# A change to a kernel

A Trainium2 kernel in raw Bass. Each change is traced through the code before it is run; then its result is given, and at the end why.

## The inputs

From the reference program:

~~~python
kernel_name = 'mk_adj_preln_d1_adj_r2_481446'
_drawn_inputs = setup_inputs
def setup_inputs(seed: int=0):
    np.random.seed(seed)
    _w = jnp.asarray
    def _rec_inputs():
        import jax
        import jax.numpy as jnp
        _gk = jax.random.key(seed)
        x = 7.22e-05 + 1 * jax.random.normal(jax.random.fold_in(_gk, 1), (64, 128, 1024), jnp.float32)
        _a = jax.random.bernoulli(jax.random.fold_in(_gk, 2), 0.125, (128, 128))
        _a = jnp.logical_or(_a, jnp.swapaxes(_a, -1, -2))
        _a = jnp.logical_or(_a, jnp.eye(128, dtype=bool))
        _af = _a.astype(jnp.float32)
        _af = _af * jax.random.uniform(jax.random.fold_in(_gk, 3), (128, 128), jnp.float32, 0.05, 0.27663)
        adj = _af
        return (x, adj)
    x, adj = _rec_inputs()
    def _L0_gnn_setup():
        import jax, jax.numpy as jnp
        import numpy as np
        N, B, T = (1024, 16, 128)
        key = jax.random.key(seed)
        k1, k2, k3, k4 = jax.random.split(key, 4)
        x = jax.random.normal(k1, (B, T, N), dtype=jnp.float32)
        weight = jax.random.normal(k2, (T, T), dtype=jnp.float32) * (1.0 / np.sqrt(T))
        bias = jax.random.normal(k3, (T,), dtype=jnp.float32) * 0.01
        u = jax.random.uniform(k4, (N * N, 2), dtype=jnp.float32, minval=1e-06, maxval=1.0 - 1e-06)
        gumbel = -jnp.log(-jnp.log(u))
        return {'x': x, 'weight': weight, 'bias': bias, 'gumbel': gumbel}
    _L0_gnn_all = _L0_gnn_setup()
    _L0_gnn_in = {k: v for k, v in _L0_gnn_all.items() if k in ('bias', 'gumbel')}
    del _L0_gnn_all
    return {'x': x, 'adj': adj, 'L0_gnn_bias': _L0_gnn_in['bias'], 'L0_gnn_gumbel': _L0_gnn_in['gumbel']}
def setup_inputs(seed=0):
    import zlib
    import numpy as np
    out = dict(_drawn_inputs(seed))
    spreads = {}
    factors = {'L0_gnn_bias': 8.0, 'L0_gnn_gumbel': 3.781}
    for name, (base, spread) in spreads.items():
        noise = np.random.default_rng([zlib.crc32(name.encode()), seed]).standard_normal(out[name].shape)
        drawn = base * np.exp(spread * noise) if base else spread * noise
        out[name] = jnp.asarray(drawn.astype(out[name].dtype))
    for name, factor in factors.items():
        out[name] = (out[name] * factor).astype(out[name].dtype)
    return out
~~~

## The kernel

This version passes the check below. Lines that stand in the diff are not repeated here, as marked.

~~~python
from contextlib import ExitStack
import concourse.bass as bass
from concourse import mybir
ALU = mybir.AluOpType
ACT = mybir.ActivationFunctionType
F32 = mybir.dt.float32
# ... lines 7 to 18 stand in the diff
    S = N // P
    H = N // 2
    G = 4
    RING = 4
    STEPS = B // G // RING
    CHUNKS_STEP = S // STEPS
    XB = 4
    assert T == P and B % (G * RING) == 0 and S % STEPS == 0 and CHUNKS_STEP == 2 and B % XB == 0
    x_btn = x.rearrange("b t n -> t b n")
    out_btn = out.rearrange("b t n -> t b n")
    gumbel_rows = gumbel.rearrange("(c p n) k -> p c n k", p=P, n=N)
    bias_col = bias.rearrange("(t a) -> t a", a=1)
    with ExitStack() as ctx:
        top = [16512]
        def place(offset, name, shape, dtype):
            return nc.alloc_sbuf_tensor_at(name, shape, dtype, offset=offset)
        def region(size):
            start = top[0]
            top[0] += size
            return start
        def keep(name, shape, dtype=F32):
            size = 1
            for s in shape[1:]:
                size *= s
            return place(region(-(-size * (2 if dtype in (BF16, F16) else 4) // 32) * 32), name, shape, dtype)
        def sem(name):
            return ctx.enter_context(nc.semaphore(name))
        ROW = 4 * N
# ... lines 47 to 69 stand in the diff
        col_a = keep("col_a", [P, S])
        col_b = keep("col_b", [P, S])
# ... lines 72 to 77 stand in the diff
        self_common = keep("self_common", [P, S])
        all_common = keep("all_common", [P, S])
        max_common = keep("max_common", [P, 1])
        inv_max = keep("inv_max", [P, 1])
        a = region(RING * G * ROW)
        x1 = place(a, "x1", [P, RING, G, N], F32)
        W_hi = place(a, "W_hi", [P, S, N], F32R)
        W_lo = place(a + S * ROW, "W_lo", [P, S, N], F32R)
        b_ = region(S * ROW)
        noise = place(b_, "noise", [P, S, N], F32)
        y = place(b_, "y", [P, N], F32)
# ... lines 89 to 109 stand in the diff
        ps = ctx.enter_context(nc.psum_tensor("ps", [P, 4, N], F32))
        SUM, COLS, ROWS, Y = 0, 1, 2, 3
        consts_ready = sem("consts_ready")
        consts_zero = sem("consts_zero")
# ... lines 114 to 131 stand in the diff
        sumsq_done = sem("sumsq_done")
        col_v_ready = sem("col_v_ready")
        col_sqrt_ready = sem("col_sqrt_ready")
        col_step = sem("col_step")
        diag_ready = sem("diag_ready")
        row_done = sem("row_done")
        feats_ready = sem("feats_ready")
# ... lines 139 to 154 stand in the diff
        x2_in = [sem(f"x2_in{k}") for k in range(XB)]
        h_ready = sem("h_ready")
        h_hi_ready = sem("h_hi_ready")
        h_lo_ready = sem("h_lo_ready")
        y_done = sem("y_done")
        y_ready = sem("y_ready")
        y_hi_ready = sem("y_hi_ready")
        y_lo_ready = sem("y_lo_ready")
        agg_done = sem("agg_done")
        scaled_ready = sem("scaled_ready")
        result_ready = sem("result_ready")
        result_stored = [sem(f"result_stored{k}") for k in range(2)]
        def rows(t):
            return t.rearrange("p (c n) -> p c n", n=P)
# ... lines 169 to 192 stand in the diff
                sp.wait_ge(result_ready, b + 1)
                sp.dma_start(out_btn[:, ds(b, 1), :], result[:, parity:parity + 1]).then_inc(result_stored[parity], 16)
            with sp.Fori(0, B // XB - 1) as i:
                b = i * XB
                for k in range(XB):
                    store(b + k, k % 2)
                    sp.dma_start(x2[:, k:k + 1], x_btn[:, ds(b + k + XB, 1), :]).then_inc(x2_in[k], 16)
            for k in range(XB):
                store(B - XB + k, k % 2)
            for k in range(2):
                sp.wait_ge(result_stored[k], 16 * (B // 2 + 1))
        @block.gpsimd
        def _(pool):
            pool.memset(ident[:], 0.0).then_inc(consts_zero, 1)
            pool.memset(ones[:], 1.0).then_inc(consts_ready, 1)
            pool.memset(zeros[:], 0.0).then_inc(consts_ready, 1)
            pool.wait_ge(consts_zero, 1)
            pool.affine_select(out=ident[:], in_=ident[:], compare_op=ALU.not_equal, fill=1.0, base=0,
# ... lines 211 to 242 stand in the diff
            with pool.Fori(0, B // XB - 1) as i:
                b = i * XB + 3
                for k in range(XB):
                    low_h(b + k + 1)
                    low_y(b + k, (3 + k) % 2)
# ... lines 248 to 287 stand in the diff
                act.copy(h_hi[:], h[:]).then_inc(h_hi_ready, 1)
            def high_y(b, parity):
                act.wait_ge(y_ready, b + 1)
# ... lines 291 to 304 stand in the diff
                    high_h(b, k, i)
                    high_y(b - 1, (k + 1) % 2)
            high_y(B - 1, (B - 1) % 2)
        @block.vector
        def _(dve):
            def refine(v, root, inv, tmp, out_, sem_, n0):
                dve.reciprocal(inv, root).then_inc(sem_, 1)
                dve.wait_ge(sem_, n0 + 1)
                dve.tensor_tensor(tmp[0], inv, inv, ALU.mult).then_inc(sem_, 1)
                dve.wait_ge(sem_, n0 + 2)
                dve.tensor_tensor(tmp[1], tmp[0], v, ALU.mult).then_inc(sem_, 1)
                dve.wait_ge(sem_, n0 + 3)
                dve.tensor_scalar(tmp[2], tmp[1], -0.5, 1.5, ALU.mult, ALU.add).then_inc(sem_, 1)
# ... lines 318 to 348 stand in the diff
            dve.wait_ge(avg_ready, 1)
            dve.tensor_tensor(feats[:], avg[:], ps[:, ROWS], ALU.mult).then_inc(feats_ready, 1)
            dve.wait_ge(noise_made, S)
            for s in range(S):
# ... lines 353 to 389 stand in the diff
                if not (isinstance(b, int) and b == 0):
                    dve.wait_ge(y_hi_ready, b)
                    dve.wait_ge(y_lo_ready, b)
# ... lines 393 to 399 stand in the diff
                                         in1=x2[:, slot], op0=ALU.add, op1=ALU.add).then_inc(result_ready, 1)
# ... lines 401 to 409 stand in the diff
                    b = i * XB + k
                    scale_y(b)
                    finish(b - 1, (k + 1) % 2, (k - 1) % XB, 16 * (i * 2 + (k - 1) // 2 + 1))
# ... lines 413 to 431 stand in the diff
                mm = pe.matmul(ps[:, COLS, s:s + 1], avg_sq[:, s * P:s * P + P], ones[:, 0:1], start=True, stop=True)
            mm.then_inc(sumsq_done, 1)
            def spread_diag(n):
                pe.wait_ge(diag_ready, n)
                for half in range(2):
                    mm = pe.matmul(ps[:, ROWS, half * H:half * H + H], ones[:],
                                   diag[:, half * (S // 2):(half + 1) * (S // 2), :], start=True, stop=True)
                mm.then_inc(row_done, 1)
            spread_diag(1)
            pe.wait_ge(feats_ready, 1)
            for s in range(S):
                if s >= 2:
                    pe.wait_ge(adj_ready, s - 1)
                for half in range(2):
                    mm = pe.matmul(ps[:, s % 2, half * H:half * H + H], feats[:, s * P:s * P + P],
                                   feats[:, half * H:half * H + H], start=True, stop=True)
                mm.then_inc(sim_done, 1)
# ... lines 449 to 472 stand in the diff
                                       nmask[:, c, half * H:half * H + H], start=(c == 0), stop=(c == S - 1))
                mm.then_inc(common_done, 1)
            def project(b):
                pe.wait_ge(h_hi_ready, b + 1)
                pe.wait_ge(h_lo_ready, b + 1)
                if not (isinstance(b, int) and b == 0):
                    pe.wait_ge(y_ready, b)
                for s in range(S):
                    node = slice(s * P, s * P + P)
                    pe.matmul(ps[:, Y, node], h_hi[:, node], w_hi[:], start=True, stop=False)
# ... lines 483 to 517 stand in the diff
                    project(b + k + 1)
                    aggregate(b + k, (1 + k) % 2)
            aggregate(B - 1, (B - 1) % 2)
_INS = ['x', 'adj', 'L0_gnn_bias', 'L0_gnn_gumbel']
_OUTS = [((64, 128, 1024), 'float32')]
def kernel(**inputs):
    import numpy as _np
    import concourse.bacc as _bacc
    from concourse import mybir as _mybir
    from concourse.bass_utils import run_bass_kernel_spmd as _run
    nc = _bacc.Bacc("TRN2", target_bir_lowering=False, num_devices=1)
    arrays, args = {}, []
    for name in _INS:
        a = _np.ascontiguousarray(inputs[name])
        arrays[f"in_{name}_dram"] = a
        args.append(nc.dram_tensor(f"in_{name}_dram", a.shape, _mybir.dt.from_np(a.dtype), kind="ExternalInput").ap())
    for i, (shape, dtype) in enumerate(_OUTS):
        dt = _mybir.dt.from_np(_np.dtype(dtype))
        args.append(nc.dram_tensor(f"out_{i}_dram", shape, dt, kind="ExternalOutput").ap())
    gnn_program(nc, *args)
    r = _run(nc, [arrays], core_ids=[0])
    got = tuple(r.results[0][f"out_{i}_dram"] for i in range(len(_OUTS)))
    return got[0]
~~~

## The check

Each version is built for the chip and then run in the instruction-level simulator with its race detector on. The run must end, and the outputs must be finite and agree with the reference within bounds. A version can fail by a data race, a semaphore race, a deadlock, NaN or inf, wrong values, a read of memory that it has not written, or a refusal by the build. The simulator fills memory that was never written with NaN and refuses most reads of bytes that still belong to an earlier tile.

## Change 1, to the kernel above

~~~diff
--- before.py
+++ after.py
@@ -7,12 +7,17 @@
 F32R = mybir.dt.float32r
 BF16 = mybir.dt.bfloat16
 F16 = mybir.dt.float16
+I32 = mybir.dt.int32
 AX_X = mybir.AxisListType.X
 RMAX = bass.bass_isa.ReduceOp.max
 ds = bass.ds
 EPS = 1e-5
 NORM_MIN = 1e-12
 DEG_MIN = 1e-6
+H_SCALE = 1024.0
+W_TOP = 2.0 ** 14
+W_MIN = 1e-30
+EXPONENT = 0x7F800000
 def gnn_program(nc, x, weight, bias, gumbel, out):
     B, T, N = x.shape
     P = 128
@@ -47,23 +52,30 @@
         ident = keep("ident", [P, P])
         ident_bf = keep("ident_bf", [P, P], BF16)
         ones = keep("ones", [P, P])
-        ones_r = keep("ones_r", [P, 2], F32R)
         zeros = keep("zeros", [P, H])
         w_in = keep("w_in", [P, P])
-        w_hi = keep("w_hi", [P, P], F32R)
-        w_lo = keep("w_lo", [P, P], F32R)
+        w_cols = keep("w_cols", [P, P])
+        w_hi = keep("w_hi", [P, P], F16)
+        w_lo = keep("w_lo", [P, P], F16)
+        w_max = keep("w_max", [P, 1])
+        w_pow = keep("w_pow", [P, 1])
+        w_pow_inv = keep("w_pow_inv", [P, 1])
+        unscale = keep("unscale", [P, 1])
         bias_sb = keep("bias_sb", [P, 1])
-        halves = keep("halves", [P, G, 2, 6])
-        mean_var = keep("mean_var", [P, G, 2])
+        halves = keep("halves", [P, 2, G, 2, 6])
+        mean_var = keep("mean_var", [P, 2, G, 2])
+        waiting = keep("waiting", [P, 1])
+        c_eps, c_neg, c_half, c_three = (keep(f"c_{n}", [P, G]) for n in ("eps", "neg", "half", "three"))
         var_eps = keep("var_eps", [P, G])
-        waiting = keep("waiting", [P, 1])
+        var_half = keep("var_half", [P, G])
+        neg_mean = keep("neg_mean", [P, G])
         stdev = keep("stdev", [P, G])
         inv0 = keep("inv0", [P, G])
         newton_a = keep("newton_a", [P, G])
         newton_b = keep("newton_b", [P, G])
         newton_c = keep("newton_c", [P, G])
-        rstd = keep("rstd", [P, B])
-        shift = keep("shift", [P, B])
+        affine = keep("affine", [P, 2, 2, G])
+        norms = keep("norms", [P, B // G, 2, G])
         col_v = keep("col_v", [P, S])
         col_sqrt = keep("col_sqrt", [P, S])
         col_inv = keep("col_inv", [P, S])
@@ -72,6 +84,7 @@
         col_c = keep("col_c", [P, S])
         inv_norm = keep("inv_norm", [P, S])
         degree = keep("degree", [P, S])
+        degree_n = keep("degree_n", [P, S])
         has_edge = keep("has_edge", [P, S])
         dinv = keep("dinv", [P, S])
         dinv_out = keep("dinv_out", [P, S])
@@ -89,21 +102,25 @@
         y_hi = place(b_ + ROW, "y_hi", [P, 2, N], F32R)
         y_lo = place(b_ + 3 * ROW, "y_lo", [P, 2, N], F32R)
         scaled = place(b_ + 5 * ROW, "scaled", [P, 2, N], F32)
+        adj_t = place(b_ + 4 * ROW, "adj_t", [P, S, N], BF16)
         c_ = region(4 * ROW)
         pairs = place(c_, "pairs", [P, 2, N, 2], F32)
         square = place(c_, "square", [P, 2, N], F32)
-        edges_common = place(c_ + 2 * ROW, "edges_common", [P, 2, N], F16)
+        weights = place(c_ + 2 * ROW, "weights", [P, 2, N], F32)
         adj = place(region(S * N * 2), "adj", [P, S, N], BF16)
         nmask = place(region(S * N * 2), "nmask", [P, S, N], BF16)
         x2 = place(region(XB * ROW), "x2", [P, XB, N], F32)
-        h = place(region(ROW), "h", [P, N], F32)
-        h_hi = place(region(ROW), "h_hi", [P, N], F32R)
-        h_lo = place(region(ROW), "h_lo", [P, N], F32R)
+        hs = region(ROW)
+        share = place(hs, "share", [P, N], F32)
+        h = place(hs, "h", [P, N], F32)
+        h_hi = place(region(ROW // 2), "h_hi", [P, N], F16)
+        h_lo = place(region(ROW // 2), "h_lo", [P, N], F16)
         g_ = region(4 * ROW)
         avg = place(g_, "avg", [P, N], F32)
         avg_sq = place(g_ + ROW, "avg_sq", [P, N], F32)
         feats = place(g_ + 2 * ROW, "feats", [P, N], F32)
         result = place(g_, "result", [P, 2, N], F32)
+        products = place(g_ + 2 * ROW, "products", [P, N], F32)
         dinv_row = place(g_ + 2 * ROW, "dinv_row", [P, N], F32)
         diag = place(g_ + 3 * ROW, "diag", [P, S, P], F32)
         assert top[0] <= nc.sbuf_usable_end
@@ -114,18 +131,24 @@
         params_in = sem("params_in")
         w_hi_ready = sem("w_hi_ready")
         w_lo_ready = sem("w_lo_ready")
-        ones_r_ready = sem("ones_r_ready")
-        x1_in = [sem(f"x1_in{k}") for k in range(RING)]
+        w_turned = sem("w_turned")
+        w_pow_step = sem("w_pow_step")
+        w_cols_ready = sem("w_cols_ready")
+        share_zero = sem("share_zero")
+        x1_in = [[sem(f"x1_in{k}_{pair}") for pair in range(2)] for k in range(RING)]
         pairs_in = [sem(f"pairs_in{k}") for k in range(2)]
         noise_made = sem("noise_made")
         halves_ready = sem("halves_ready")
         mean_var_ready = sem("mean_var_ready")
         var_eps_ready = sem("var_eps_ready")
         stdev_ready = sem("stdev_ready")
+        inv0_ready = sem("inv0_ready")
         newton_step = sem("newton_step")
-        norm_ready = sem("norm_ready")
+        affine_ready = sem("affine_ready")
+        norms_ready = sem("norms_ready")
         h1_ready = sem("h1_ready")
-        h1_summed = sem("h1_summed")
+        pair_summed = sem("pair_summed")
+        share_summed = sem("share_summed")
         sum_done = sem("sum_done")
         avg_ready = sem("avg_ready")
         avg_sq_ready = sem("avg_sq_ready")
@@ -139,16 +162,17 @@
         sim_done = sem("sim_done")
         adj_ready = sem("adj_ready")
         sym_done = sem("sym_done")
-        nmask_act = sem("nmask_act")
-        nmask_dve = sem("nmask_dve")
+        adj_t_ready = sem("adj_t_ready")
+        nmask_offdiag = sem("nmask_offdiag")
+        nmask_ready = sem("nmask_ready")
         common_done = sem("common_done")
         self_ready = sem("self_ready")
-        edges_all = sem("edges_all")
-        edges_ready = sem("edges_ready")
+        square_all = sem("square_all")
         square_ready = sem("square_ready")
+        degree_ready = sem("degree_ready")
+        weights_ready = sem("weights_ready")
         W_hi_ready = sem("W_hi_ready")
         W_lo_ready = sem("W_lo_ready")
-        deg_done = sem("deg_done")
         max_ready = sem("max_ready")
         dinv_ready = sem("dinv_ready")
         dinv_row_ready = sem("dinv_row_ready")
@@ -169,24 +193,27 @@
         block = ctx.enter_context(nc.Block())
         @block.sync
         def _(sp):
-            def load_group(j, k):
-                sp.dma_start(x1[:, k], x_btn[:, ds((j * RING + k) * G, G), :]).then_inc(x1_in[k], 16)
-            def load_pairs(j, k):
-                sp.dma_start(pairs[:, k], gumbel_rows[:, j * 2 + k]).then_inc(pairs_in[k], 16)
+            def load_pair(j, k, pair):
+                sp.dma_start(x1[:, k, 2 * pair:2 * pair + 2],
+                             x_btn[:, ds((j * RING + k) * G + 2 * pair, 2), :]).then_inc(x1_in[k][pair], 16)
             for k in range(RING):
-                load_group(0, k)
+                for pair in range(2):
+                    load_pair(0, k, pair)
                 if k == 0:
                     sp.dma_start(w_in[:], weight).then_inc(params_in, 16)
                     sp.dma_start(bias_sb[:], bias_col).then_inc(params_in, 16)
-                if k % 2:
-                    load_pairs(0, k // 2)
             with sp.Fori(1, STEPS) as j:
                 for k in range(RING):
-                    sp.wait_ge(h1_summed, (j - 1) * RING + k + 1)
-                    load_group(j, k)
-                    if k % 2:
-                        sp.wait_ge(noise_made, (j - 1) * 2 + k // 2 + 1)
-                        load_pairs(j, k // 2)
+                    g = (j - 1) * RING + k
+                    for pair in range(2):
+                        sp.wait_ge(pair_summed, 2 * g + pair + 1)
+                        if pair == 0:
+                            sp.wait_ge(share_summed, g + 1)
+                        load_pair(j, k, pair)
+            for c in range(S):
+                if c >= 2:
+                    sp.wait_ge(noise_made, c - 1)
+                sp.dma_start(pairs[:, c % 2], gumbel_rows[:, c]).then_inc(pairs_in[c % 2], 16)
             for k in range(XB):
                 sp.dma_start(x2[:, k], x_btn[:, k]).then_inc(x2_in[k], 16)
             def store(b, parity):
@@ -211,32 +238,56 @@
                                pattern=[[-1, P]], channel_multiplier=1).then_inc(consts_ready, 1)
             pool.wait_ge(consts_ready, 3)
             pool.tensor_copy(ident_bf[:], ident[:]).then_inc(consts_ready, 1)
-            pool.wait_ge(params_in, 32)
-            pool.wait_ge(w_hi_ready, 1)
-            pool.tensor_tensor(w_lo[:], w_in[:], w_hi[:].bitcast(F32), ALU.subtract).then_inc(w_lo_ready, 1)
+            for tile, value in ((c_eps, EPS), (c_neg, -1.0), (c_half, H_SCALE / 2), (c_three, 1.5 * H_SCALE)):
+                pool.memset(tile[:], value).then_inc(consts_ready, 1)
+            pool.memset(share[:], 0.0).then_inc(share_zero, 1)
+            pool.wait_ge(consts_ready, 8)
+            pool.wait_ge(share_zero, 1)
             with pool.Fori(0, STEPS) as j:
-                for k in range(2):
-                    pool.wait_ge(pairs_in[k], 16 * (j + 1))
-                    pool.tensor_tensor(noise[:, ds(j * 2 + k, 1), :], pairs[:, k:k + 1, :, 1], pairs[:, k:k + 1, :, 0],
-                                       ALU.subtract).then_inc(noise_made, 1)
+                for k in range(RING):
+                    g = j * RING + k
+                    mean, var = (mean_var[:, k % 2, :, n] for n in range(2))
+                    scale, shift = (affine[:, k % 2, n] for n in range(2))
+                    pool.wait_ge(mean_var_ready, (g + 1) * G)
+                    pool.tensor_tensor(var_eps[:], var, c_eps[:], ALU.add).then_inc(var_eps_ready, 1)
+                    pool.tensor_tensor(neg_mean[:], mean, c_neg[:], ALU.mult).then_inc(newton_step, 1)
+                    pool.wait_ge(var_eps_ready, g + 1)
+                    pool.tensor_tensor(var_half[:], var_eps[:], c_half[:], ALU.mult).then_inc(newton_step, 1)
+                    pool.wait_ge(inv0_ready, g + 1)
+                    pool.tensor_tensor(newton_a[:], inv0[:], inv0[:], ALU.mult).then_inc(newton_step, 1)
+                    pool.wait_ge(newton_step, 6 * g + 3)
+                    pool.tensor_tensor(newton_b[:], newton_a[:], var_half[:], ALU.mult).then_inc(newton_step, 1)
+                    pool.wait_ge(newton_step, 6 * g + 4)
+                    pool.tensor_tensor(newton_c[:], c_three[:], newton_b[:], ALU.subtract).then_inc(newton_step, 1)
+                    pool.wait_ge(newton_step, 6 * g + 5)
+                    pool.tensor_tensor(scale, newton_c[:], inv0[:], ALU.mult).then_inc(newton_step, 1)
+                    pool.wait_ge(newton_step, 6 * g + 6)
+                    pool.tensor_tensor(shift, neg_mean[:], scale, ALU.mult).then_inc(affine_ready, 1)
+                    pool.wait_ge(h1_ready, g * G + 1)
+                    pool.tensor_tensor(share[:], share[:], x1[:, k, 0], ALU.add).then_inc(share_summed, 1)
+            for c in range(S):
+                pool.wait_ge(pairs_in[c % 2], 16 * (c // 2 + 1))
+                pool.tensor_tensor(noise[:, c], pairs[:, c % 2, :, 1], pairs[:, c % 2, :, 0],
+                                   ALU.subtract).then_inc(noise_made, 1)
             def low_h(b):
                 pool.wait_ge(h_hi_ready, b + 1)
                 if not (isinstance(b, int) and b == 0):
                     pool.wait_ge(y_done, b)
-                pool.tensor_tensor(h_lo[:], h[:], h_hi[:].bitcast(F32), ALU.subtract).then_inc(h_lo_ready, 1)
+                pool.tensor_tensor(h_lo[:], h[:], h_hi[:], ALU.subtract).then_inc(h_lo_ready, 1)
             def low_y(b, parity):
                 pool.wait_ge(y_hi_ready, b + 1)
                 if not (isinstance(b, int) and b < 2):
                     pool.wait_ge(agg_done, b - 1)
                 pool.tensor_tensor(y_lo[:, parity], y[:], y_hi[:, parity].bitcast(F32),
                                    ALU.subtract).then_inc(y_lo_ready, 1)
-            for s in range(S):
+            low_h(0)
+            for s in range(S):
+                if s == S - 1:
+                    pool.wait_ge(self_ready, S)
+                    pool.partition_all_reduce(all_common[:], self_common[:], P, RMAX).then_inc(max_ready, 1)
                 pool.wait_ge(W_hi_ready, s + 1)
-                pool.tensor_tensor(W_lo[:, s], square[:, s % 2], W_hi[:, s].bitcast(F32),
+                pool.tensor_tensor(W_lo[:, s], weights[:, s % 2], W_hi[:, s].bitcast(F32),
                                    ALU.subtract).then_inc(W_lo_ready, 1)
-            pool.wait_ge(self_ready, S)
-            pool.partition_all_reduce(all_common[:], self_common[:], P, RMAX).then_inc(max_ready, 1)
-            low_h(0)
             for b in range(3):
                 low_h(b + 1)
                 low_y(b, b % 2)
@@ -248,40 +299,38 @@
             low_y(B - 1, (B - 1) % 2)
         @block.scalar
         def _(act):
-            act.wait_ge(params_in, 32)
-            act.copy(w_hi[:], w_in[:]).then_inc(w_hi_ready, 1)
-            act.wait_ge(consts_ready, 1)
-            act.copy(ones_r[:], ones[:, 0:2]).then_inc(ones_r_ready, 1)
-            with act.Fori(0, STEPS) as j:
+            act.wait_ge(w_turned, 2)
+            act.copy(w_hi[:], ps[:, Y, 0:P]).then_inc(w_hi_ready, 1)
+            def stdev_of(g):
+                act.wait_ge(var_eps_ready, g + 1)
+                act.activation(stdev[:], var_eps[:], ACT.Sqrt).then_inc(stdev_ready, 1)
+            def h1(g, k, q):
+                act.activation(x1[:, k, q], x1[:, k, q], ACT.Relu, scale=affine[:, k % 2, 0, q:q + 1],
+                               bias=affine[:, k % 2, 1, q:q + 1]).then_inc(h1_ready, 1)
+            def h1_group(j, k, last=False):
+                g = j * RING + k
+                act.wait_ge(affine_ready, g + 1)
+                for q in range(G):
+                    if q == G - 1 and not last:
+                        stdev_of(g + 1)
+                    h1(g, k, q)
+            stdev_of(0)
+            with act.Fori(0, STEPS - 1) as j:
                 for k in range(RING):
-                    g = j * RING + k
-                    act.wait_ge(var_eps_ready, g + 1)
-                    act.activation(stdev[:], var_eps[:], ACT.Sqrt).then_inc(stdev_ready, 1)
-                    act.wait_ge(norm_ready, g + 1)
-                    for q in range(G):
-                        act.activation(x1[:, k, q], x1[:, k, q], ACT.Relu, scale=rstd[:, ds(g * G + q, 1)],
-                                       bias=shift[:, ds(g * G + q, 1)]).then_inc(h1_ready, 1)
+                    h1_group(j, k)
+            for k in range(RING):
+                h1_group(STEPS - 1, k, last=(k == RING - 1))
             act.wait_ge(sum_done, 1)
-            act.activation(avg_sq[:], ps[:, SUM], ACT.Square, scale=1.0 / B).then_inc(avg_sq_ready, 1)
-            act.activation(avg[:], ps[:, SUM], ACT.Copy, scale=1.0 / B).then_inc(avg_ready, 1)
+            act.activation(avg_sq[:], ps[:, SUM], ACT.Square, scale=1.0 / (B * H_SCALE)).then_inc(avg_sq_ready, 1)
+            act.activation(avg[:], ps[:, SUM], ACT.Copy, scale=1.0 / (B * H_SCALE)).then_inc(avg_ready, 1)
             act.wait_ge(col_v_ready, 1)
             act.activation(col_sqrt[:], col_v[:], ACT.Sqrt).then_inc(col_sqrt_ready, 1)
-            for s in range(S):
-                act.wait_ge(sym_done, s + 1)
-                act.activation(nmask[:, s, 0:H], ps[:, 2 + s % 2, 0:H], ACT.Sign).then_inc(nmask_act, 1)
-            for s in range(S):
-                act.wait_ge(edges_ready, s + 1)
-                if s >= 2:
-                    act.wait_ge(W_lo_ready, s - 1)
-                act.activation(square[:, s % 2], edges_common[:, s % 2], ACT.Square).then_inc(square_ready, 1)
-                act.wait_ge(square_ready, s + 1)
-                act.copy(W_hi[:, s], square[:, s % 2]).then_inc(W_hi_ready, 1)
             def high_h(b, slot, turn):
                 act.wait_ge(x2_in[slot], 16 * (turn + 1))
                 if not (isinstance(b, int) and b == 0):
                     act.wait_ge(h_lo_ready, b)
-                act.activation(h[:], x2[:, slot], ACT.Relu, scale=rstd[:, ds(b, 1)],
-                               bias=shift[:, ds(b, 1)]).then_inc(h_ready, 1)
+                scale, shift = (norms[:, ds(turn, 1), n, slot:slot + 1] for n in range(2))
+                act.activation(h[:], x2[:, slot], ACT.Relu, scale=scale, bias=shift).then_inc(h_ready, 1)
                 act.wait_ge(h_ready, b + 1)
                 if not (isinstance(b, int) and b == 0):
                     act.wait_ge(y_done, b)
@@ -291,14 +340,32 @@
                 if not (isinstance(b, int) and b < 2):
                     act.wait_ge(agg_done, b - 1)
                 act.copy(y_hi[:, parity], y[:]).then_inc(y_hi_ready, 1)
+            act.wait_ge(norms_ready, B // G)
             high_h(0, 0, 0)
+            for s in range(S):
+                act.wait_ge(sym_done, s + 1)
+                act.copy(adj_t[:, s], ps[:, 2 + s % 2]).then_inc(adj_t_ready, 1)
+            for s in range(S):
+                act.wait_ge(common_done, s + 1)
+                if s >= 2:
+                    act.wait_ge(weights_ready, s - 1)
+                    act.wait_ge(degree_ready, s - 1)
+                act.activation(square[:, s % 2], ps[:, s % 2], ACT.Square).then_inc(square_all, 1)
+                if s:
+                    act.wait_ge(weights_ready, s)
+                    act.copy(W_hi[:, s - 1], weights[:, (s - 1) % 2]).then_inc(W_hi_ready, 1)
             act.wait_ge(col_v_ready, 2)
             act.activation(col_sqrt[:], col_v[:], ACT.Sqrt).then_inc(col_sqrt_ready, 1)
-            act.wait_ge(row_done, 2)
-            act.copy(dinv_row[:], ps[:, ROWS]).then_inc(dinv_row_ready, 1)
-            for b in range(3):
-                high_h(b + 1, b + 1, 0)
-                high_y(b, b % 2)
+            act.wait_ge(weights_ready, S)
+            act.copy(W_hi[:, S - 1], weights[:, (S - 1) % 2]).then_inc(W_hi_ready, 1)
+            high_y(0, 0)
+            for b in range(1, 4):
+                high_h(b, b, 0)
+                if b > 1:
+                    high_y(b - 1, (b - 1) % 2)
+                if b == 1:
+                    act.wait_ge(row_done, 2)
+                    act.copy(dinv_row[:], ps[:, ROWS]).then_inc(dinv_row_ready, 1)
             with act.Fori(1, B // XB) as i:
                 for k in range(XB):
                     b = i * XB + k
@@ -318,31 +385,59 @@
                 dve.wait_ge(sem_, n0 + 4)
                 dve.tensor_tensor(out_, tmp[2], inv, ALU.mult).then_inc(sem_, 1)
                 dve.wait_ge(sem_, n0 + 5)
-            with dve.Fori(0, STEPS) as j:
+            dve.wait_ge(w_turned, 1)
+            dve.tensor_reduce(w_max[:], ps[:, Y, 0:P], AX_X, ALU.max, apply_absolute_value=True).then_inc(w_pow_step, 1)
+            dve.wait_ge(w_pow_step, 1)
+            dve.tensor_scalar(w_pow[:], w_max[:], W_MIN, None, ALU.max).then_inc(w_pow_step, 1)
+            dve.wait_ge(w_pow_step, 2)
+            dve.tensor_scalar(w_pow_inv[:].bitcast(I32), w_pow[:].bitcast(I32), EXPONENT, None,
+                              ALU.bitwise_and).then_inc(w_pow_step, 1)
+            dve.wait_ge(w_pow_step, 3)
+            dve.tensor_scalar(unscale[:], w_pow_inv[:], 1.0 / (W_TOP * H_SCALE), None, ALU.mult).then_inc(w_pow_step, 1)
+            dve.reciprocal(w_pow[:], w_pow_inv[:]).then_inc(w_pow_step, 1)
+            dve.wait_ge(w_pow_step, 5)
+            dve.tensor_scalar(w_cols[:], ps[:, Y, 0:P], w_pow[:, 0:1], W_TOP, ALU.mult, ALU.mult).then_inc(w_cols_ready, 1)
+            dve.wait_ge(w_hi_ready, 1)
+            dve.tensor_tensor(w_lo[:], ps[:, Y, 0:P], w_hi[:], ALU.subtract).then_inc(w_lo_ready, 1)
+            def invert(g):
+                dve.wait_ge(stdev_ready, g + 1)
+                dve.reciprocal(inv0[:], stdev[:]).then_inc(inv0_ready, 1)
+            def note(g, parity):
+                dve.wait_ge(affine_ready, g + 1)
+                dve.tensor_scalar(norms[:, ds(g, 1)], affine[:, parity:parity + 1], 1.0, None,
+                                  ALU.mult).then_inc(norms_ready, 1)
+            def statistics(j, k, first=False):
+                g = j * RING + k
+                for q in range(G):
+                    if q % 2 == 0:
+                        dve.wait_ge(x1_in[k][q // 2], 16 * (j + 1))
+                    dve.bn_stats(halves[:, k % 2, q, 0], x1[:, k, q, 0:H]).then_inc(halves_ready, 1)
+                    if q:
+                        dve.wait_ge(halves_ready, (g * G + q) * 2)
+                    dve.bn_stats(halves[:, k % 2, q, 1], x1[:, k, q, H:N]).then_inc(halves_ready, 1)
+                    if q:
+                        dve.bn_aggr(mean_var[:, k % 2, q - 1], halves[:, k % 2, q - 1]).then_inc(mean_var_ready, 1)
+                    if q == 0 and not first:
+                        invert(g - 1)
+                    if q == G - 1 and not first:
+                        note(g - 1, (k - 1) % 2)
+                dve.wait_ge(halves_ready, (g + 1) * G * 2)
+                dve.memset(waiting[:], 0.0)
+                dve.bn_aggr(mean_var[:, k % 2, G - 1], halves[:, k % 2, G - 1]).then_inc(mean_var_ready, 1)
+            for k in range(RING):
+                statistics(0, k, first=(k == 0))
+            with dve.Fori(1, STEPS) as j:
                 for k in range(RING):
-                    g = j * RING + k
-                    dve.wait_ge(x1_in[k], 16 * (j + 1))
-                    for q in range(G):
-                        for half in range(2):
-                            dve.bn_stats(halves[:, q, half], x1[:, k, q, half * H:half * H + H]).then_inc(halves_ready, 1)
-                    dve.wait_ge(halves_ready, (g + 1) * 2 * G)
-                    dve.memset(waiting[:], 0.0)
-                    for q in range(G):
-                        dve.bn_aggr(mean_var[:, q], halves[:, q]).then_inc(mean_var_ready, 1)
-                    dve.wait_ge(mean_var_ready, (g + 1) * G)
-                    dve.tensor_scalar(var_eps[:], mean_var[:, :, 1], EPS, None, ALU.add).then_inc(var_eps_ready, 1)
-                    dve.wait_ge(stdev_ready, g + 1)
-                    refine(var_eps[:], stdev[:], inv0[:], (newton_a[:], newton_b[:], newton_c[:]),
-                           rstd[:, ds(g * G, G)], newton_step, g * 5)
-                    dve.scalar_tensor_tensor(out=shift[:, ds(g * G, G)], in0=mean_var[:, :, 0], scalar=-1.0,
-                                             in1=rstd[:, ds(g * G, G)], op0=ALU.mult, op1=ALU.mult).then_inc(norm_ready, 1)
+                    statistics(j, k)
+            invert(B // G - 1)
+            note(B // G - 1, 1)
             dve.wait_ge(sumsq_done, 1)
             dve.tensor_scalar(col_v[:], ps[:, COLS, 0:S], NORM_MIN ** 2, None, ALU.max).then_inc(col_v_ready, 1)
             dve.wait_ge(col_sqrt_ready, 1)
             cols = (col_a[:], col_b[:], col_c[:])
             refine(col_v[:], col_sqrt[:], col_inv[:], cols, inv_norm[:], col_step, 0)
             ident_rows = ident[:].unsqueeze(1).to_broadcast([P, S, P])
-            dve.wait_ge(consts_ready, 4)
+            dve.wait_ge(consts_ready, 8)
             dve.tensor_tensor(diag[:], ident_rows, inv_norm[:].unsqueeze(2).to_broadcast([P, S, P]),
                               ALU.mult).then_inc(diag_ready, 1)
             dve.wait_ge(row_done, 1)
@@ -353,37 +448,39 @@
                 dve.wait_ge(sim_done, s + 1)
                 dve.tensor_tensor(adj[:, s], ps[:, s % 2], noise[:, s], ALU.is_gt).then_inc(adj_ready, 1)
             for s in range(S):
-                dve.wait_ge(sym_done, s + 1)
-                dve.tensor_scalar(nmask[:, s, H:N], ps[:, 2 + s % 2, H:N], 1.0, None, ALU.min).then_inc(nmask_dve, 1)
+                node = slice(s * P, s * P + P)
+                dve.wait_ge(adj_t_ready, s + 1)
+                dve.tensor_tensor(nmask[:, s], adj[:, s], adj_t[:, s], ALU.max).then_inc(nmask_offdiag, 1)
+                dve.wait_ge(nmask_offdiag, s + 1)
+                dve.tensor_tensor(nmask[:, s, node], nmask[:, s, node], ident_bf[:], ALU.max).then_inc(nmask_ready, 1)
             for s in range(S):
                 node = slice(s * P, s * P + P)
                 dve.wait_ge(common_done, s + 1)
+                dve.tensor_reduce(self_common[:, s:s + 1], ps[:, s % 2, node], AX_X, ALU.max).then_inc(self_ready, 1)
+                dve.wait_ge(square_all, s + 1)
+                dve.scalar_tensor_tensor(out=square[:, s % 2, node], in0=ps[:, s % 2, node], scalar=1.0,
+                                         in1=square[:, s % 2, node], op0=ALU.is_gt,
+                                         op1=ALU.mult).then_inc(square_ready, 1)
+                dve.wait_ge(square_ready, s + 1)
+                dve.tensor_tensor_reduce(products[:], square[:, s % 2], adj_t[:, s], 1.0, 0.0, ALU.mult, ALU.add,
+                                         degree[:, s:s + 1]).then_inc(degree_ready, 1)
                 if s >= 2:
-                    dve.wait_ge(square_ready, s - 1)
-                dve.tensor_tensor(edges_common[:, s % 2], ps[:, s % 2], adj[:, s], ALU.mult).then_inc(edges_all, 1)
-                dve.tensor_reduce(self_common[:, s:s + 1], ps[:, s % 2, node], AX_X, ALU.max).then_inc(self_ready, 1)
-                dve.wait_ge(edges_all, s + 1)
-                dve.scalar_tensor_tensor(out=edges_common[:, s % 2, node], in0=ps[:, s % 2, node], scalar=1.0,
-                                         in1=edges_common[:, s % 2, node], op0=ALU.is_gt,
-                                         op1=ALU.mult).then_inc(edges_ready, 1)
+                    dve.wait_ge(W_lo_ready, s - 1)
+                dve.tensor_tensor(weights[:, s % 2], square[:, s % 2], adj[:, s], ALU.mult).then_inc(weights_ready, 1)
             dve.wait_ge(max_ready, 1)
             dve.tensor_reduce(max_common[:], all_common[:], AX_X, ALU.max).then_inc(col_step, 1)
             dve.wait_ge(col_step, 6)
             dve.reciprocal(inv_max[:], max_common[:]).then_inc(col_step, 1)
             dve.wait_ge(col_step, 7)
-            dve.wait_ge(deg_done, 1)
-            dve.tensor_scalar(degree[:], ps[:, COLS, 0:2 * S:2], inv_max[:, 0:1], None, ALU.mult).then_inc(col_step, 1)
+            dve.wait_ge(degree_ready, S)
+            dve.tensor_scalar(degree_n[:], degree[:], inv_max[:, 0:1], None, ALU.mult).then_inc(col_step, 1)
             dve.wait_ge(col_step, 8)
-            dve.tensor_scalar(col_v[:], degree[:], DEG_MIN, None, ALU.max).then_inc(col_v_ready, 1)
-            dve.tensor_scalar(has_edge[:], degree[:], 0.0, None, ALU.is_gt).then_inc(col_step, 1)
+            dve.tensor_scalar(col_v[:], degree_n[:], DEG_MIN, None, ALU.max).then_inc(col_v_ready, 1)
+            dve.tensor_scalar(has_edge[:], degree_n[:], 0.0, None, ALU.is_gt).then_inc(col_step, 1)
             dve.wait_ge(col_sqrt_ready, 2)
             refine(col_v[:], col_sqrt[:], col_inv[:], cols, inv_norm[:], col_step, 9)
             dve.tensor_tensor(dinv[:], inv_norm[:], has_edge[:], ALU.mult).then_inc(dinv_ready, 1)
             dve.wait_ge(dinv_ready, 1)
-            dve.tensor_scalar(dinv_out[:], dinv[:], inv_max[:, 0:1], None, ALU.mult).then_inc(dinv_ready, 1)
-            dve.wait_ge(dinv_ready, 2)
-            dve.tensor_tensor(diag[:], ident_rows, dinv_out[:].unsqueeze(2).to_broadcast([P, S, P]),
-                              ALU.mult).then_inc(diag_ready, 1)
             dinv_rows = dinv[:].unsqueeze(2).to_broadcast([P, S, P])
             def scale_y(b):
                 dve.wait_ge(y_done, b + 1)
@@ -393,7 +490,8 @@
                 dve.tensor_tensor(rows(y[:]), rows(ps[:, Y]), dinv_rows, ALU.mult).then_inc(y_ready, 1)
             def finish(b, parity, slot, stored):
                 dve.wait_ge(agg_done, b + 1)
-                dve.tensor_tensor(scaled[:, parity], ps[:, parity], dinv_row[:], ALU.mult).then_inc(scaled_ready, 1)
+                dve.scalar_tensor_tensor(out=scaled[:, parity], in0=ps[:, parity], scalar=unscale[:, 0:1],
+                                         in1=dinv_row[:], op0=ALU.mult, op1=ALU.mult).then_inc(scaled_ready, 1)
                 dve.wait_ge(scaled_ready, b + 1)
                 dve.wait_ge(result_stored[parity], stored)
                 dve.scalar_tensor_tensor(out=result[:, parity], in0=scaled[:, parity], scalar=bias_sb[:, 0:1],
@@ -401,9 +499,15 @@
             dve.nop().then_inc(result_stored[0], 16)
             dve.nop().then_inc(result_stored[1], 16)
             scale_y(0)
+            dve.tensor_scalar(dinv_out[:], dinv[:], inv_max[:, 0:1], None, ALU.mult).then_inc(dinv_ready, 1)
+            dve.wait_ge(dinv_ready, 2)
+            dve.tensor_tensor(diag[:], ident_rows, dinv_out[:].unsqueeze(2).to_broadcast([P, S, P]),
+                              ALU.mult).then_inc(diag_ready, 1)
+            scale_y(1)
             dve.wait_ge(dinv_row_ready, 1)
             for b in range(3):
-                scale_y(b + 1)
+                if b:
+                    scale_y(b + 1)
                 finish(b, b % 2, b, 16 * (b // 2 + 1))
             with dve.Fori(1, B // XB) as i:
                 for k in range(XB):
@@ -413,19 +517,29 @@
             finish(B - 1, (B - 1) % 2, XB - 1, 16 * ((B - 1) // 2 + 1))
         @block.tensor
         def _(pe):
+            def turn(src):
+                pe.transpose(ps[:, Y, 0:P], src, ident[:]).then_inc(w_turned, 1)
             pe.wait_ge(consts_ready, 4)
             for half in range(2):
                 pe.matmul(ps[:, SUM, half * H:half * H + H], ident[:], zeros[:], start=True, stop=False)
+            pe.wait_ge(params_in, 32)
+            turn(w_in[:])
+            pe.wait_ge(w_cols_ready, 1)
+            turn(w_cols[:])
             with pe.Fori(0, STEPS) as j:
                 for k in range(RING):
-                    for q in range(G):
-                        pe.wait_ge(h1_ready, (j * RING + k) * G + q + 1)
+                    g = j * RING + k
+                    for q in range(1, G):
+                        pe.wait_ge(h1_ready, g * G + q + 1)
                         for half in range(2):
                             mm = pe.matmul(ps[:, SUM, half * H:half * H + H], ident[:],
                                            x1[:, k, q, half * H:half * H + H], start=False, stop=False)
-                    mm.then_inc(h1_summed, 1)
+                        if q % 2:
+                            mm.then_inc(pair_summed, 1)
+            pe.wait_ge(share_summed, B // G)
             for half in range(2):
-                mm = pe.matmul(ps[:, SUM, half * H:half * H + H], ident[:], zeros[:], start=False, stop=True)
+                mm = pe.matmul(ps[:, SUM, half * H:half * H + H], ident[:], share[:, half * H:half * H + H],
+                               start=False, stop=True)
             mm.then_inc(sum_done, 1)
             pe.wait_ge(avg_sq_ready, 1)
             for s in range(S):
@@ -449,24 +563,15 @@
             pe.wait_ge(adj_ready, S)
             for s in range(S):
                 if s >= 2:
-                    pe.wait_ge(nmask_act, s - 1)
-                    pe.wait_ge(nmask_dve, s - 1)
-                for half in range(2):
-                    bank = ps[:, 2 + s % 2, half * H:half * H + H]
-                    mine = range(half * (S // 2), (half + 1) * (S // 2))
-                    for d in mine:
-                        block_d = bank[:, (d - mine[0]) * P:(d - mine[0] + 1) * P]
-                        pe.matmul(block_d, adj[:, d, s * P:s * P + P], ident_bf[:], start=(d == mine[0]), stop=False)
-                        if d == s:
-                            pe.matmul(block_d, ident_bf[:], ident_bf[:], start=False, stop=False)
-                    mm = pe.matmul(bank, ident_bf[:], adj[:, s, half * H:half * H + H], start=False, stop=True)
+                    pe.wait_ge(adj_t_ready, s - 1)
+                for d in range(S):
+                    mm = pe.matmul(ps[:, 2 + s % 2, d * P:d * P + P], adj[:, d, s * P:s * P + P], ident_bf[:],
+                                   start=True, stop=True)
                 mm.then_inc(sym_done, 1)
-            pe.wait_ge(nmask_act, S)
-            pe.wait_ge(nmask_dve, S)
+            pe.wait_ge(nmask_ready, S)
             for s in range(S):
                 if s >= 2:
-                    pe.wait_ge(edges_ready, s - 1)
-                    pe.wait_ge(self_ready, s - 1)
+                    pe.wait_ge(square_ready, s - 1)
                 for c in range(S):
                     for half in range(2):
                         mm = pe.matmul(ps[:, s % 2, half * H:half * H + H], nmask[:, c, s * P:s * P + P],
@@ -483,35 +588,30 @@
                     pe.matmul(ps[:, Y, node], h_hi[:, node], w_lo[:], start=False, stop=False)
                     mm = pe.matmul(ps[:, Y, node], h_lo[:, node], w_hi[:], start=False, stop=True)
                 mm.then_inc(y_done, 1)
-            def aggregate(b, parity):
+            def aggregate(b, parity, first=False):
                 pe.wait_ge(y_hi_ready, b + 1)
-                pe.wait_ge(y_lo_ready, b + 1)
                 if not (isinstance(b, int) and b < 2):
                     pe.wait_ge(scaled_ready, b - 1)
                 for s in range(S):
-                    node = slice(s * P, s * P + P)
-                    for y_part, W_part in ((y_hi, W_hi), (y_hi, W_lo), (y_lo, W_hi)):
+                    if first:
+                        pe.wait_ge(W_lo_ready, s + 1)
+                    for W_part in (W_hi, W_lo):
                         for half in range(2):
-                            mm = pe.matmul(ps[:, parity, half * H:half * H + H], y_part[:, parity, node],
-                                           W_part[:, s, half * H:half * H + H],
-                                           start=(s == 0 and y_part is y_hi and W_part is W_hi),
-                                           stop=(s == S - 1 and y_part is y_lo))
+                            pe.matmul(ps[:, parity, half * H:half * H + H], y_hi[:, parity, s * P:s * P + P],
+                                      W_part[:, s, half * H:half * H + H],
+                                      start=(s == 0 and W_part is W_hi), stop=False)
+                pe.wait_ge(y_lo_ready, b + 1)
+                for s in range(S):
+                    for half in range(2):
+                        mm = pe.matmul(ps[:, parity, half * H:half * H + H], y_lo[:, parity, s * P:s * P + P],
+                                       W_hi[:, s, half * H:half * H + H], start=False, stop=(s == S - 1))
                 mm.then_inc(agg_done, 1)
             pe.wait_ge(w_lo_ready, 1)
             project(0)
-            pe.wait_ge(W_hi_ready, S)
-            pe.wait_ge(W_lo_ready, S)
-            pe.wait_ge(ones_r_ready, 1)
-            for s in range(S):
-                for c in range(S):
-                    for part in (W_hi, W_lo):
-                        mm = pe.matmul(ps[:, COLS, 2 * s:2 * s + 2], part[:, c, s * P:s * P + P], ones_r[:],
-                                       start=(c == 0 and part is W_hi), stop=(c == S - 1 and part is W_lo))
-            mm.then_inc(deg_done, 1)
+            project(1)
+            pe.wait_ge(square_ready, S)
+            aggregate(0, 0, first=True)
             spread_diag(2)
-            project(1)
-            pe.wait_ge(edges_ready, S)
-            aggregate(0, 0)
             with pe.Fori(0, (B - 2) // 2) as i:
                 b = i * 2 + 1
                 for k in range(2):
~~~

### Trace

1. Hunks in order.
   - Constants: I32, `H_SCALE`, `W_TOP`, `W_MIN`, `EXPONENT`.
   - Tiles: `w_hi`/`w_lo` become F16. Among the new are `w_cols`, `c_*`, `affine`, `norms`, `degree_n` and doubled `halves`/`mean_var`.
   - Aliases: `adj_t` at `b_+4*ROW`, `weights` at `c_+2*ROW`, `share` over `h`, `products` at `g_+2*ROW`.
   - Semaphores: `x1_in` is split by pair, and several are renamed.
   - SP: loads by pair, with gumbel pairs after all `x1` loads.
   - Pool: Newton steps, `share`, late noise, `low_h(0)` moved ahead of the W loop.
   - ACT: `w_hi` from PSUM, stdev interleaved, `adj_t`, `square`.
   - DVE: weight scaling, `statistics`, `note`, nmask, degree, `unscale`.
   - PE: `turn`, `share` in the sum, transposes only, no degree matmuls, `aggregate` reordered.

2. Weight preamble. `turn(w_in[:])` writes `ps[:, Y, 0:P]` (bank 6). DVE waits `w_turned` 1 and steps `w_pow_step` through waits 1, 2, 3 and 5. The second `turn` waits `w_cols_ready`, so DVE's reads of bank 6 have ended. ACT waits `w_turned` 2, and DVE's `w_lo` waits `w_hi_ready`, so these two reads of bank 6 do not meet. `w_cols` has row maxima in [2^14, 2^15), inside fp16. `h` is 1024 times a normalised value, roughly 6000 at most, inside fp16 too. `unscale` is indexed by output feature, which is the partition of the aggregate. The bitwise step uses I32 views, and 0x7F800000 is exact in fp32; the Trainium skill gives raw-bit mode as exact.

3. Constant counts. `consts_ready` now reaches 8, while PE still waits for 4. Could a later memset supply the fourth count? The Trainium skill calls the non-TensorE queues strict FIFO, and the fourth increment is `ident_bf`. The ones, zeros and `affine_select` increments are drained by Pool's wait for 3, so 4 means `ident_bf`.

4. Statistics, g=0, 1, 15. At q=1 the wait is `(g*4+1)*2`: both halves of q=0 are in before `bn_aggr` of q=0. The tail waits 8(g+1). At g=1, `invert(0)` follows q=0 and `note(0, 0)` follows `bn_aggr` of q=2. At k=0 in the loop, parity `(k-1)%2` is 1, matching odd g-1. The closing `note(15, 1)` brings `norms_ready` to 16 = `B // G`.

5. Newton on Pool. Per group `newton_step` gains six: neg_mean, var_half, a, b, c, scale. Waits 6g+3 to 6g+6 fit. Is `affine[:, k%2]` overwritten at g+2 while ACT reads group g? The write waits `inv0_ready` g+3, hence `stdev_of(g+2)`, which ACT issues in group g+1 behind every `h1` of g. DVE's `note(g)` precedes the `mean_var_ready` increments of g+2 on its FIFO. `neg_mean` is rewritten only after Pool waited `h1_ready` 4g+1, which follows `affine_ready`.

6. Could that loop deadlock? For g=1: ACT does h1 q0 to q2 of group 0, then waits `var_eps_ready` 2. Pool needs `h1_ready` 1 (given) and `mean_var_ready` 8. DVE's `statistics(1)` needs `stdev_ready` 1 and `affine_ready` 1, both given. It advances. The last group has `last=True`, so no sixteenth-plus stdev is requested.

7. x1 ring. PE increments `pair_summed` at q=1 and q=3, two per group. SP's pair 0 waits 2g+1 and `share_summed` g+1; pair 1 waits 2g+2. q=0 is read by Pool, the rest by PE, so each reader is covered. The final matmul adds `share` after `share_summed` 16.

8. Gumbel. Chunk c≥2 waits `noise_made` c-1, so chunk c-2 is consumed. Pool waits 16*(c//2+1). Eight chunks fill `noise` before DVE's `noise_made` S.

9. Aliases. `adj_t` covers rows 4 to 7 of `noise`; ACT writes it after `sym_done`, after PE's `adj_ready` S, so `noise` is dead. Its last DVE read (`products`) precedes `scale_y(1)`, which gates `y_lo[:, 1]`, and precedes `scaled`. `square` and `weights` replace `pairs`, dead by then. `products` replaces `feats` after all sim matmuls; `dinv_row` follows `row_done` 2. `h` replaces `share` after `sum_done`.

10. adj_t and nmask. Each 128-column block is written with start=True and nothing accumulates across blocks. PE's reuse waits `adj_t_ready` s-1. nmask gets the maximum and then the identity, the second waiting `nmask_offdiag` s+1.

11. Common loop. For s≥2 PE waits `square_ready` s-1; that DVE increment follows `square_all`, so ACT's read has ended, and it follows the reduce in FIFO. ACT's `square` at s≥2 waits weights and degree of s-2. DVE's `weights` waits `W_lo_ready` s-1, hence `W_hi(s-2)` too.
   Between `common_done` and `square_all`, ACT reads all of `ps[:, s % 2]` while DVE's `tensor_reduce` reads `node` in one of those banks. The Trainium skill says two engines reading one bank and quadrant at once collide on silicon. Both are reads and no bytes change. Whether the check flags read against read is not shown; this is the open point.

12. Is the tail of the W chain circular? ACT waits `col_v_ready` 2 before `W_hi(7)`. DVE needs `max_ready`, and Pool reduces at s=7 before waiting `W_hi_ready` 8, after `W_lo(6)`, whose `W_hi(6)` ACT made in trip 7. All proceed. Degree sums common² times `adj_t`, equal to the removed column sums, since common is symmetric.

13. Start of the pipeline. `project(1)` needs `y_ready` 1, `h_hi_ready` 2 and `h_lo_ready` 2; ACT's `high_y(0, 0)` then `high_h(1)` supply the high part, Pool's `low_h(1)` the low. `aggregate(0)` takes `W_lo_ready` s+1 and `y_lo_ready` 1. `spread_diag(2)` waits the diag issued before `scale_y(1)`. ACT copies `dinv_row` before `high_h(2)`; `project(2)` comes later on PE. Counts continue into the loops: ACT at b=4 does `high_y(3)`.

14. Operands. Pool touches only SBUF. Matmul pairs are F16 with F16, or F32R with F32R. `norms[:, ds(turn, 1), n, slot:slot+1]` has one element per partition with an extra unit dimension. Space falls, since `h_hi` and `h_lo` halve.

15. Weighing. No unordered write, wrong count or cycle appears. The riskiest new access is ACT's square beside DVE's reduce on one PSUM bank. It is read-only on both sides, and `pe.wait_ge(square_ready, s - 1)` orders the following write. A bank-conflict report there is the main way this could fail, with a refusal of the extra-dimension scale operand behind it. The forecast is a pass.

Verdict before the run: it passes the check (chance of passing: 68 in 100).

### Result

The version failed with a data race.

~~~text
PsumBankConflict: PSUM bank conflict (core 0): Activation READ(ps) and the earlier DVE READ(ps) both use PSUM bank 0, partitions 0-31, and nothing orders them: the earlier instruction is DVE instruction #280 and engine Activation is only synchronized with DVE instructions through #279.
Prior Instruction I-1281 : DVE TensorReduce wait:S[common_done]>=1 out=[dt.float32@self_common_91_set:[[8, 128], [1, 1]]] in=[dt.float32@ps_set:[[4096, 128], [1, 128]]] op=AluOpType.max axis=AxisListType.X  update:S[self_ready]++1
Current Instruction I-717 : ACT Activation wait:S[common_done]>=1 out=[dt.float32@square_105_set:[[2048, 128], [1, 1024]]] in=[dt.float32@ps_set:[[4096, 128], [1, 1024]], 0, 1, 0] func=ActivationFunctionType.Square  update:S[square_all]++1
~~~

## Trying a fix

Step 11 found this fault: at s=0, ACT's Square (I-717) and DVE's TensorReduce (I-1281) both wait only for `common_done` 1, and both read PSUM bank 0. ACT must wait for the reduce's own increment, `self_ready` s+1; `square_all` already orders DVE's next read.

~~~diff
--- before.py
+++ after.py
@@ -348,4 +348,5 @@
             for s in range(S):
                 act.wait_ge(common_done, s + 1)
+                act.wait_ge(self_ready, s + 1)
                 if s >= 2:
                     act.wait_ge(weights_ready, s - 1)
~~~

The reads of one chunk become reduce, then Square, then DVE's masked product, each behind a semaphore. No cycle arises: DVE's reduce of s follows `weights` of s-1, which needs `W_lo` of s-3, from ACT's trip s-2, and the Square of ACT's trip s-1, all ahead of ACT's wait in trip s. No count changes, since the wait adds no increment. What remains is a second fault later in the pipeline, which the first stopped the run from reaching; the traced waits there hold, so a pass is likely. Chance of passing: 82 in 100.

The patched version passed the check.

The run confirms that the added `self_ready` wait cures the fault: the square now follows the reduce of its own chunk. The patch gives up the overlap of those two reads and keeps the rest of the change. The `common_done` wait left beside it adds no order, since the reduce already waits for that count. No second fault appeared. The patched version was not run on a chip.

## Why change 1 failed

The Trainium skill's PSUM page gives the rule: two engines on one bank and quadrant at once collide, reads against reads included. Before the change DVE alone read these banks in the common loop, because ACT squared `edges_common` from SBUF.

A chip would be harmed too where the reads overlap: the page measured `PSUM_COLLISION` on 20 of 20 executes, with mostly wrong data for colliding readers. This kernel on a chip: not run.

The trace in hindsight. Step 11 found the exact pair and then left it open: "Both are reads and no bytes change. Whether the check flags read against read is not shown". It had itself stated the collision rule, and then set it aside. Step 15 repeated "read-only on both sides" and forecast a pass. The line it leaned on, `pe.wait_ge(square_ready, s - 1)`, orders only the later PE write and says nothing about the two reads. Its "No unordered write" asked too narrow a question.

The removed lines for `nmask` pointed the same way: the old ACT and DVE reads took `0:H` and `H:N`, two different banks.

Step 6 is loosely worded: sixteen `stdev_of` calls are made, and only a seventeenth is withheld. Step 14's list of matmul pairs is incomplete: the sum pairs F32 with F32 (`ident[:]` with `share`), and the transposes of `adj` pair BF16 with BF16 (`adj` with `ident_bf`). The other risk that step 15 named, a refusal of the extra-dimension scale operand, did not appear: the patched version keeps that operand and passed.

To carry over. When a change moves a PSUM read to a second engine, check that a wait orders it against every access that another engine makes to the same bank and quadrant. Two engines' reads with no order between them there are a conflict, and a wait that protects the next write does not separate them.
